# A change to a kernel

A Trainium2 kernel in raw Bass. Each change is traced through the code before it is run; then its result is given, and at the end why.

## The inputs

The reference program's inputs, by name, type and shape:

~~~text
L0_attn_hidden_states: float32 [4, 1024, 256]
L0_attn_cons_vec: float32 [16]
L0_attn_Wq: float32 [256, 256]
L0_attn_bq: float32 [256]
L0_attn_Wk: float32 [256, 256]
L0_attn_bk: float32 [256]
L0_attn_Wv: float32 [256, 256]
L0_attn_bv: float32 [256]
L0_attn_cg_W: float32 [256, 16]
L0_attn_cg_b: float32 [16]
L0_attn_am_W: float32 [16, 16]
L0_attn_am_b: float32 [16]
L0_attn_ca_Win: float32 [256, 768]
L0_attn_ca_bin: float32 [768]
L0_attn_ca_Wout: float32 [256, 256]
L0_attn_ca_bout: float32 [256]
L0_attn_mc_Win: float32 [256, 768]
L0_attn_mc_bin: float32 [768]
L0_attn_mc_Wout: float32 [256, 256]
L0_attn_mc_bout: float32 [256]
L0_attn_Wo: float32 [256, 256]
L0_attn_bo: float32 [256]
L0_ffn_router_w: float32 [256, 8]
L0_ffn_router_b: float32 [8]
L0_ffn_we_gate: float32 [8, 256, 256]
L0_ffn_we_up: float32 [8, 256, 256]
L0_ffn_we_down: float32 [8, 256, 256]
L1_attn_Wq: float32 [256, 256]
L1_attn_Wk: float32 [256, 256]
L1_attn_Wv: float32 [256, 256]
L1_attn_Wo: float32 [256, 256]
L1_attn_alpha_raw: float32 [1, 16, 1, 1]
L1_attn_beta_raw: float32 [1, 16, 1, 1]
L1_ffn_gate_w: float32 [16, 256]
L1_ffn_Wg: float32 [16, 1024, 256]
L1_ffn_Wu: float32 [16, 1024, 256]
L1_ffn_Wd: float32 [16, 256, 1024]
L1_ffn_Sg: float32 [512, 256]
L1_ffn_Su: float32 [512, 256]
L1_ffn_Sd: float32 [256, 512]
~~~

## The kernel

This version passes the check below. Parts that the changes do not touch are left out, as marked.

~~~python
import concourse.bass as bass
from concourse import mybir
from contextlib import ExitStack
F32 = mybir.dt.float32
BF16 = mybir.dt.bfloat16
I32 = mybir.dt.int32
ALU = mybir.AluOpType
ACT = mybir.ActivationFunctionType
AX = mybir.AxisListType
P = 128
B, T, D = 4, 1024, 256
N = B * T
KD = D // P
CH = 512
NCH = N // CH
TT = CH // P
H16, HD16 = 16, 16
H64, HD64 = 4, 64
NT32 = N // P
NE8 = 8
# ... lines 21 to 29 left out
        self.sem, self.names, self.n, self.at = sem, list(names), len(names), 0
        self.index = {x: k for k, x in enumerate(self.names)}
    def start(self, eng):
        eng.sem_inc(self.sem, self.n)
    def value(self, i, name, back=0):
        return (i + (1 - back)) * self.n + (self.index[name] + 1)
    def wait(self, eng, i, name, back=0, alone=False):
# ... lines 37 to 47 left out
        self.at = (self.at + 1) % self.n
class Count:
    def __init__(self, sem):
        self.sem, self.base = sem, 0
    def wait(self, eng, value):
        eng.wait_ge(self.sem, self.base + value)
    def up(self, ins, by=1):
        return ins.then_inc(self.sem, by)
    def start(self, eng, by):
        eng.sem_inc(self.sem, by)
class Moves:
    def __init__(self, sem, n=1, credit=1):
        self.sem, self.n, self.credit = sem, n, credit
    def start(self, eng):
        eng.sem_inc(self.sem, 16 * self.n)
    def wait(self, eng, i, back=0):
# ... lines 64 to 68 left out
        self.sem, self.passed, self.at = sem, passed, 0
# ... lines 70 to 75 left out
    def wait(self, eng, name, alone=False):
# ... lines 77 to 81 left out
        self.nc, self.ctx, self.name = nc, ctx, name
        self.passed, self.lent, self.sems = scr["passed"], scr["lent"], []
    def sb(self, name, shape, dt=F32):
        return self.ctx.enter_context(self.nc.sbuf_tensor(f"{self.name}_{name}", shape, dt))
# ... lines 86 to 89 left out
    def sem(self, name):
        sem = self.lent["free"].pop(0) if self.lent["free"] else self.kept(name)
        self.sems.append(sem)
        return sem
# ... lines 94 to 98 left out
        numbers = sorted(x.num for x in self.sems)
# ... lines 100 to 109 left out
def rows(w):
    return w.rearrange("(k p) n -> p k n", p=P)
def column(v):
    return v.rearrange("(k p) -> p k", p=P)
# ... lines 114 to 117 left out
def load_all(eng, pairs, sem):
    for dst, src in pairs:
        eng.dma_start(dst, src, allow_slow_non_contiguous=True).then_inc(sem, 16)
    return 16 * len(pairs)
def fill_identity(nc, pool, ident, made, before=0):
# ... lines 123 to 128 left out
    for c, part in enumerate(parts):
        steps.done(nc.vector.tensor_copy(part, last), (*job, "part", c))
# ... lines 131 to 142 left out
def project_hidden(nc, io, scr):
    with ExitStack() as ctx:
        st = Stage(nc, ctx, "proj", scr)
        T_KINDS = ("mod", "q", "k", "q2", "k2")
        PARTS = {"q": 3, "k": 3}
        WHOLE = ("q2", "k2")
        w = {x: st.sb("w_" + x, [P, KD, D]) for x in T_KINDS}
        wv = st.sb("wv", [P, KD, 2 * D])
        bias = {x: st.sb("b_" + x, [P, KD]) for x in (*PARTS, *WHOLE)}
# ... lines 152 to 158 left out
        part = {x: st.sb(x + "_part", [P, KD, n, CH], BF16) for x, n in PARTS.items()}
# ... lines 160 to 172 left out
        act_s = st.steps("act", [x for x in jobs if x[1] in on_act])
        dve_s = st.steps("dve", dve_names)
# ... lines 175 to 178 left out
        s_w, s_modps, s_modb = st.sem("weights"), st.sem("modps"), st.sem("modb")
        block = st.block()
        ca, cab = io["L0_attn_ca_Win"], io["L0_attn_ca_bin"]
        weights = [(w["q"][:], rows(io["L0_attn_Wq"])), (w["k"][:], rows(io["L0_attn_Wk"])), (w["mod"][:], rows(io["cg_W16"])),
# ... lines 183 to 192 left out
        def _(sp):
# ... lines 194 to 196 left out
            with sp.Fori(0, NCH // 2) as i:
                for j in range(2):
                    here = slice(j * CH, (j + 1) * CH)
# ... lines 200 to 214 left out
        def _(pe):
            pe.wait_ge(s_w, 16 * len(weights))
# ... lines 217 to 235 left out
        def _(act):
            act.wait_ge(s_modb, 2)
            act_s.start(act)
            with act.Fori(0, NCH // 2) as i:
                for n, job in enumerate(jobs):
# ... lines 241 to 247 left out
                    elif kind in WHOLE:
                        if m == 0:
                            stored[kind, j].wait(act, i, back=1)
                        ins = nc.scalar.activation(whole[kind][j][:, m, :], bank[n % BANKS][:], ACT.Identity,
                                                   bias=bias[kind][:, m:m + 1])
                    else:
                        dve_s.wait(act, i, split_names((1 - j, kind, m), PARTS[kind])[-1], back=1 - j)
                        ins = nc.scalar.activation(full[kind][:, m, :], bank[n % BANKS][:], ACT.Identity,
                                                   bias=bias[kind][:, m:m + 1])
                    act_s.done(ins, job)
        @block.vector
        def _(dve):
            dve.wait_ge(s_w, 16 * len(weights))
# ... lines 261 to 267 left out
            with dve.Fori(0, NCH // 2) as i:
                for n, job in enumerate(jobs):
# ... lines 270 to 280 left out
                    elif kind == "v":
                        mm.wait(dve, i, job)
                        heads = lambda a: a.rearrange("p (h c) -> p h c", c=HD16)
# ... lines 284 to 296 left out
def quad_attention(nc, scr, name, parts_q, parts_k, v, out):
    GROUPS, KT, HALF, Q = H16, T // P, 2, 4
# ... lines 299 to 304 left out
    with ExitStack() as ctx:
        st = Stage(nc, ctx, name, scr)
        SLOTS, NPROBS, RING = 3, 4, 3
        qs = [st.sb(f"q{s}", [P, Q, T], BF16) for s in range(SLOTS)]
        ks = [st.sb(f"k{s}", [P, Q, T], BF16) for s in range(SLOTS)]
        vs = [st.sb(f"v{s}", [P, KT, Q, 32]) for s in range(SLOTS)]
        ident = st.sb("ident", [P, P], BF16)
# ... lines 312 to 323 left out
        s_made, s_set = st.sem("made"), st.sem("set")
        s_const = [st.sem(f"const{s}") for s in range(SLOTS)]
        s_load = [st.sem(f"load{s}") for s in range(SLOTS)]
# ... lines 327 to 334 left out
        NL = 25
# ... lines 336 to 338 left out
        for m in range(AHEAD):
            users += [("max", 4 * m + x) for x in range(4)] + [("turn", 0)] * (m == KT + 1)
# ... lines 341 to 343 left out
        bank_of = {x: n % RING for n, x in enumerate(users)}
# ... lines 345 to 360 stand in the diff
            def store(h):
                sp.wait_ge(s_res, h + 1)
                g = h // 2
                for j in range(Q):
                    sp.dma_start(out[g * 64 + j * HD16:g * 64 + (j + 1) * HD16, h % 2 * CH:(h % 2 + 1) * CH], res[h % 2][32 * j:32 * j + HD16, :])\
# ... lines 366 to 368 left out
            for g in range(GROUPS):
                store(2 * g)
                if g + SLOTS < GROUPS:
                    sp.wait_ge(s_val, (g + 1) * HALF * KT)
# ... lines 373 to 377 left out
        def _(pe):
# ... lines 379 to 382 left out
            def maxima(m, pair):
                g, h, half, x = split(m)
                s, t, keys = g % SLOTS, half * TT + x // 2, x % 2
                if m % 16 == 0 and pair == 0:
                    pe.wait_ge(s_load[s], (g // SLOTS + 1) * 16 * NL)
                for j in (2 * pair, 2 * pair + 1):
                    ring_free(("max", 4 * m + j))
                    nc.tensor.matmul(ring[bank_of["max", 4 * m + j]][:], qs[s][first(j), place(j), t * P:(t + 1) * P],
                                     ks[s][first(j), place(j), keys * CH:(keys + 1) * CH], start=True, stop=True).then_inc(s_max, 1)
# ... lines 392 to 439 left out
        def _(act):
# ... lines 441 to 445 left out
            def acc_out(h):
                act.wait_ge(s_val, (h + 1) * KT)
# ... lines 448 to 453 stand in the diff
                if t == 1 and h:
# ... lines 455 to 464 left out
        def _(dve):
# ... lines 466 to 474 left out
            def make_shift(h):
                dve.wait_ge(s_red, (h + 1) * 4 * KT)
                if h >= 2:
                    dve.wait_ge(s_turn, h - 1)
                to = shift[h % 2][:].rearrange("p t (e c) -> p t e c", e=2)[:, :, :, 32:36].rearrange("p t e (j c) -> p t e j c", c=2)
# ... lines 480 to 482 left out
                V.tensor_copy(to[:, :, :, :, 0], least[h % 2][:]).then_inc(s_low, 1)
                dve.wait_ge(s_low, 2 * h + 2)
                V.tensor_tensor(to[:, :, :, :, 1], least[h % 2][:], to[:, :, :, :, 0], ALU.subtract).then_inc(s_shift, 1)
# ... lines 486 to 504 left out
        def _(pool):
# ... lines 506 to 523 left out
            def place_shift(h):
                g, s, cols = h // 2, h // 2 % SLOTS, slice(h % 2 * CH, (h % 2 + 1) * CH)
                pool.wait_ge(s_copied, h + 1)
                for e, r in ((1, slice(32, 64)), (0, slice(96, 128))):
                    pool.dma_start(qs[s][r, 2 * e:2 * e + 2, cols], turned[h % 2][r, :].unsqueeze(1).broadcast_to([32, 2, CH])).then_inc(s_placed[h % 2], 16)
            place_shift(0)
            place_shift(1)
            for h in range(HALVES):
# ... lines 532 to 534 left out
                pool.dma_start(scr["sums"].rearrange("(j c) -> j c", c=CH), got[h % 2][HD16:P:32, :]).then_inc(s_gone, 16)
# ... lines 536 to 544 left out
                for j in range(Q):
                    pool.dma_start(inv[32 * j:32 * j + HD16, :], scr["turned"][j * CH:(j + 1) * CH].unsqueeze(0).broadcast_to([HD16, CH])).then_inc(s_inv, 16)
# ... lines 547 to 550 left out
def pair_attention(nc, scr, name, q, k, v, out):
    PAIRS, KT, HALF = B * 2, T // P, 2
# ... lines 553 to 556 left out
    heads = ((0, slice(0, 64)), (1, slice(64, 128)))
    with ExitStack() as ctx:
        st = Stage(nc, ctx, name, scr)
        SLOTS = 3
        qs = [st.sb(f"q{s}", [P, T]) for s in range(SLOTS)]
        ks = [st.sb(f"k{s}", [P, T]) for s in range(SLOTS)]
        vs = [st.sb(f"v{s}", [P, KT, P]) for s in range(SLOTS)]
        SPLITS = 2
        part = {x: [st.sb(f"{x}{s}", [P, T], BF16) for s in range(SPLITS)] for x in ("qh", "ql", "kh", "kl")}
        ident = st.sb("ident", [P, P], BF16)
# ... lines 567 to 579 left out
        maxima_at = lambda m: early[m % 3] if m < AHEAD else sm
# ... lines 581 to 586 stand in the diff
        s_sc, s_exp, s_val = st.sem("scored"), st.sem("exped"), st.sem("values_done")
        s_add, s_tot, s_sum = st.sem("probs_added"), st.sem("totalled"), st.sem("sums_out")
# ... lines 589 to 599 stand in the diff
        @block.sync
        def _(sp):
            for p in range(PAIRS):
# ... lines 603 to 610 stand in the diff
                        store(sp, g)
# ... lines 612 to 616 left out
        def _(pe):
# ... lines 618 to 624 stand in the diff
                elif m >= 3:
                    pe.wait_ge(s_red, m - 2)
                if m < AHEAD:
                    pairs = [(qs[s], ks[s])]
                else:
                    x = {y: part[y][p % SPLITS] for y in part}
# ... lines 631 to 648 left out
            def scores(u):
# ... lines 650 to 659 left out
                for a, r in heads:
                    last = nc.tensor.matmul(sc[u % 2][:, a, :], ones16[r, :], shiftT[g % 2][r, :], start=False, stop=True)
                last.then_inc(s_sc, 1)
            def values(u):
                p, g, h, t = unit(u)
# ... lines 665 to 670 stand in the diff
            def sum_keys(g):
                pe.wait_ge(s_add, (g + 1) * (KT - 1))
# ... lines 673 to 675 left out
                for a, r in heads:
# ... lines 677 to 698 left out
        def _(act):
            def place_shift(g):
                act.wait_ge(s_turn, g + 1)
                if g >= 2:
                    act.wait_ge(s_sc, (g - 1) * KT)
# ... lines 704 to 709 left out
            def acc_out(g):
                act.wait_ge(s_val, (g + 1) * KT)
# ... lines 712 to 714 left out
            def high_part(p, x, of):
# ... lines 716 to 718 left out
                nc.scalar.activation(part[x][p % SPLITS][:], of[p % SLOTS][:], ACT.Copy).then_inc(s_high, 1)
# ... lines 720 to 722 left out
            for u in range(UNITS):
# ... lines 724 to 730 left out
                if u >= NPROBS:
                    act.wait_ge(s_val, u - NPROBS + 1)
                    before = u - NPROBS
                    act.wait_ge(s_add, before // KT * (KT - 1) + max(before % KT, 1))
# ... lines 735 to 744 left out
        def _(dve):
# ... lines 746 to 755 left out
            def make_shift(g):
                dve.wait_ge(s_red, (g + 1) * KT)
                if g >= 2:
                    dve.wait_ge(s_turn, g - 1)
                to = shift[g % 2][:].rearrange("p t (a c) -> p t a c", a=2)
# ... lines 761 to 763 left out
                V.tensor_tensor(to[:, :, :, 1], least[g % 2][:], to[:, :, :, 0], ALU.subtract).then_inc(s_shift, 1)
# ... lines 765 to 771 left out
            def low_part(p, x, of, high, n):
                dve.wait_ge(s_high, 2 * p + n)
                V.tensor_tensor(part[x][p % SPLITS][:], of[p % SLOTS][:], part[high][p % SPLITS][:], ALU.subtract).then_inc(s_rest, 1)
# ... lines 775 to 798 left out
        def _(pool):
# ... lines 800 to 807 left out
            for u in range(UNITS):
# ... lines 809 to 814 left out
                elif t:
                    pool.wait_ge(s_add, g * (KT - 1) + t - 1)
# ... lines 817 to 820 left out
def mix_and_project(nc, io, scr):
    with ExitStack() as ctx:
        st = Stage(nc, ctx, "mix", scr)
        WHOLE = ("q", "k")
        w = {x: st.sb("w_" + x, [P, KD, D]) for x in ("mix", "q", "k", "v")}
        bias = {x: st.sb("b_" + x, [P, KD]) for x in ("mix", "q", "k")}
        bv, b_scaled = st.sb("bv", [P, D]), st.sb("b_scaled", [P, KD])
        plain = [st.sb(f"plain{j}", [P, KD, CH]) for j in range(2)]
        causal = [st.sb(f"causal{j}", [P, KD, CH]) for j in range(2)]
        share = st.sb("share", [P, KD, CH])
        mixed = [st.sb(f"mixed{j}", [P, KD, CH]) for j in range(2)]
# ... lines 832 to 841 left out
        act_s = st.steps("act", [x for x in jobs if x[1] != "v"])
        dve_s = st.steps("dve", dve_names)
        emptied = lambda job: dve_s if job[1] == "v" else act_s
# ... lines 845 to 860 stand in the diff
            with sp.Fori(0, B) as i:
                for j in range(2):
                    here = slice(j * CH, (j + 1) * CH)
                    dve_s.wait(sp, i, (j, "mix", KD - 1), alone=True)
                    stored["mix"].done(sp.dma_start(rows(scr["mixed"][bass.ds(i * D, D), here]), mixed[j][:]))
# ... lines 866 to 873 left out
        def _(pool):
            with pool.Fori(0, B) as i:
                for j in range(2):
                    here = slice(j * CH, (j + 1) * CH)
                    dve_s.wait(pool, i, (j, "mix", KD - 1), back=1)
                    loaded[j].done(pool.dma_start(causal[j][:], rows(scr["ctx2"][bass.ds(i * D, D), here])))
# ... lines 880 to 893 stand in the diff
                    for kd in range(KD):
                        if kind == "v":
                            lhs, rhs, out = mixed[j][:, kd, m * P:(m + 1) * P], w["v"][:, kd, :], bank[n % BANKS][:, 0:D]
                        else:
                            lhs, out = w[kind][:, kd, m * P:(m + 1) * P], bank[n % BANKS][:]
                            rhs = (causal if kind == "mix" else mixed)[j][:, kd, :]
                        last = nc.tensor.matmul(out, lhs, rhs, start=(kd == 0), stop=(kd == KD - 1))
# ... lines 901 to 908 stand in the diff
                    if kind == "v":
                        continue
                    mm.wait(act, i, job)
                    if kind == "mix":
                        dve_s.wait(act, i, (1 - j, "mix", m), back=1 - j)
# ... lines 914 to 927 stand in the diff
                    if kind == "mix":
# ... lines 929 to 933 left out
                        dve_s.done(nc.vector.scalar_tensor_tensor(mixed[j][:, m, :], plain[j][:, m, :], 1.0 - CAUSAL_W, share[:, m, :],
# ... lines 935 to 940 stand in the diff
def norm_names(j, tiles=TT):
    return [(j, "stats", t) for t in range(tiles)] + [(j, "aggr", t) for t in range(tiles)] + [(j, "eps"), (j, "inverse")]\
        + [(j, "normed", t) for t in range(tiles)]
def norm_start(nc, dve, dve_s, i, j, y, stats, mv, var, tiles=TT, summed=True):
# ... lines 945 to 953 left out
def norm_end(nc, dve, dve_s, act_s, i, j, y, mv, std, inv, out, tiles=TT):
# ... lines 955 to 960 left out
def meta_output(nc, io, scr):
    with ExitStack() as ctx:
        st = Stage(nc, ctx, "close", scr)
        w = {x: st.sb("w_" + x, [P, KD, D]) for x in ("mix", "out")}
        b_mix, b_scaled, b_out = st.sb("b_mix", [P, KD]), st.sb("b_scaled", [P, KD]), st.sb("b_out", [P, D])
        ident, wr = st.sb("ident", [P, P]), st.sb("wr", [P, KD, NE8])
        two = lambda n, s: [st.sb(f"{n}{j}", s) for j in range(2)]
        plain, meta, x, mixed = two("plain", [P, KD, CH]), two("meta", [P, KD, CH]), two("x", [P, TT, D]), two("mixed", [P, KD, CH])
# ... lines 969 to 988 left out
        mm, act_s, dve_s = order("mm", mm_names), order("act", act_names), order("dve", dve_names)
# ... lines 990 to 1015 stand in the diff
                    load(k + 2)
# ... lines 1017 to 1029 left out
                    pool_s.done(nc.gpsimd.tensor_tensor(xb[k % 2][:, t, :], x[k % 2][:, t, :], b_out[:], ALU.add), ("xb", k, t))
# ... lines 1031 to 1037 stand in the diff
                    for kd in range(KD):
                        last = nc.tensor.matmul(bank_mix[m][:], w["mix"][:, kd, m * P:(m + 1) * P], meta[k % 2][:, kd, :], start=(kd == 0), stop=(kd == KD - 1))
                    mm.done(last, ("mix", k, m))
            def route(k):
                act_s.wait(pe, ("turn", k, KD - 1))
                dve_s.wait(pe, ("summed", min(k + 1, NCH - 1), 0))
                for t in range(TT):
                    for kd in range(KD):
                        last = nc.tensor.matmul(bank_out[0][:, t * NE8:(t + 1) * NE8], newT[k % 2][:, kd, t * P:(t + 1) * P], wr[:, kd, :],
                                                start=(kd == 0), stop=(kd == KD - 1))
                mm.done(last, ("router", k))
            pe.wait_ge(s_mix, 32)
# ... lines 1050 to 1056 stand in the diff
                    if k:
# ... lines 1058 to 1060 left out
                    for kd in range(KD):
                        last = nc.tensor.matmul(bank_out[t][:, 0:D], mixed[k % 2][:, kd, t * P:(t + 1) * P], w["out"][:, kd, :], start=(kd == 0), stop=(kd == KD - 1))
# ... lines 1063 to 1076 left out
        def _(act):
# ... lines 1078 to 1087 left out
            act.wait_ge(s_b, 1)
# ... lines 1089 to 1103 left out
        def _(dve):
            V = nc.vector
            def mix(k):
                for m in range(KD):
                    act_s.wait(dve, ("mix", k, m))
                    if k >= 2:
                        mm.wait(dve, ("out", k - 2, TT - 1))
# ... lines 1111 to 1117 stand in the diff
                for t in range(TT):
# ... lines 1119 to 1133 left out
                    mm.wait(dve, ("turn", k - 2, KD - 1))
# ... lines 1135 to 1141 stand in the diff
        if bank_of(jobs[m]) == bank_of(jobs[n]):
            return jobs[m], 0
    return next(jobs[m] for m in range(len(jobs) - 1, -1, -1) if bank_of(jobs[m]) == bank_of(jobs[n])), 1
def routed_experts(nc, io, scr):
    E, W = NE8, 2 * D
    NONE = 3e38
    G8 = 16
# ... lines 1149 to 1155 stand in the diff
        logit, eq, rank, sel1, sel2, rest, place = (full(n) for n in ("logit", "eq", "rank", "sel1", "sel2", "rest", "place"))
# ... lines 1157 to 1160 left out
        cnt, tiles, begin = (st.sb(n, [P, E]) for n in ("cnt", "tiles", "begin"))
        end = [st.sb(f"end{k}", [P, E]) for k in range(4)]
# ... lines 1163 to 1173 left out
        g0, late, g1, free, to = slot("g0"), slot("late"), slot("g1"), slot("free"), slot("to")
# ... lines 1175 to 1181 left out
        pre = plan[:, 0:NT32 * E].rearrange("p (t e) -> p t e", e=E)
        slots = plan[:, NT32 * E:NT32 * E + 2 * NTILES].rearrange("p (v n) -> p v n", v=2)
# ... lines 1184 to 1190 stand in the diff
        s_sc = [st.kept(f"scattered{k}") for k in range(YB)]
        s_tx, s_xT, s_gu, s_sil, s_h = (st.sem(n) for n in ("x_turned", "xT_ready", "up_done", "silu_ready", "h_ready"))
        s_th, s_hT, s_d, s_y = (st.sem(n) for n in ("h_turned", "hT_ready", "down_done", "y_ready"))
        block = st.block()
# ... lines 1195 to 1201 stand in the diff
                sp.dma_start(wd[:, :, e, :], rows(io["L0_ffn_we_down"][e])).then_inc(s_w, 16)
# ... lines 1203 to 1206 left out
        def _(pool):
            G = nc.gpsimd
            iota = lambda out, pattern, base, mult: G.iota(out, pattern=pattern, base=base, channel_multiplier=mult, allow_small_or_imprecise_dtypes=True)
            iota(first[:], [[-1, E]], E, 0).then_inc(s_made, 1)
# ... lines 1211 to 1239 left out
        def _(pe):
# ... lines 1241 to 1285 left out
            pe.wait_ge(s_w, 16 * 3 * E)
# ... lines 1287 to 1330 left out
        def _(dve):
            V, tt = nc.vector, nc.vector.tensor_tensor
            n = [0]
            def step(ins):
                n[0] += 1
                ins.then_inc(c_, 1)
# ... lines 1337 to 1343 stand in the diff
            step(tt(eq[:], logit[:], wide(m1[:]), ALU.is_equal))
# ... lines 1345 to 1406 left out
            V.tensor_copy(to_i[:], to[:]).then_inc(s_idx, 1)
# ... lines 1408 to 1422 left out
def add_routed(nc, io, scr):
    with ExitStack() as ctx:
        st = Stage(nc, ctx, "blend", scr)
        ident, shares = st.sb("ident", [P, P]), st.sb("shares", [P, 2, NT32])
        two = lambda n, s: [st.sb(f"{n}{j}", s) for j in range(2)]
        x, ya, yb, part, y, new = (two(n, [P, TT, D]) for n in ("x", "ya", "yb", "part", "y", "new"))
# ... lines 1429 to 1439 left out
        mm, dve_s = order("mm", turns), order("dve", dve_names)
        act_s = order("act", [x_ for k in CHUNKS for x_ in [("sqrt", k)] + turns[KD * k:KD * (k + 1)]])
        s_in, s_made = st.sem("in"), st.sem("made")
# ... lines 1443 to 1446 left out
        def _(sp):
            def load(k):
                if k >= 2:
                    dve_s.wait(sp, ("summed", k - 2, TT - 1))
                for to, from_ in ((ya, scr["y2"][0:N]), (x, scr["x1"]), (yb, scr["y2"][N:2 * N])):
                    sp.dma_start(to[k % 2][:], tokens(from_, k)).then_inc(s_loaded[k % 2], 16)
# ... lines 1453 to 1486 left out
        def _(dve):
# ... lines 1488 to 1505 left out
            dve.wait_ge(s_in, 16)
# ... lines 1507 to 1519 left out
HH = 2
HP = H16 // HH
# ... lines 1522 to 1528 left out
def memory_projections(nc, io, scr):
# ... lines 1530 to 1534 left out
    with ExitStack() as ctx:
        st = Stage(nc, ctx, "mproj", scr)
        wk, wq, wv = (st.sb(x, [P, KD, D]) for x in ("wk", "wq", "wv"))
        ident = st.sb("ident", [P, P])
# ... lines 1539 to 1607 left out
        mm, act_s, dve_s = order("mm", jobs), order("act", act_names), order("dve", dve_names)
        pool_s = order("pool", [("masked", g, t) for g in range(G) for t in range(TILES)])
        s_w, s_wide, s_made, s_share = (st.sem(n) for n in ("weights_k", "weights_v_q", "made", "share"))
# ... lines 1611 to 1614 left out
        weights = [(wk[:], rows(io["m_WkT"])), (raw[:], column(io["m_alpha16"])), (wv[:], rows(io["m_WvT"])), (wq[:], rows(io["m_WqT"]))]
# ... lines 1616 to 1826 left out
def memory_steps(nc, io, scr):
    MEM_W = 0.1
    SPC = C64 // SUB
    W = 32
    SLOTS, AHEAD = 4, 2
    ROUNDS = NC64 // SLOTS
    with ExitStack() as ctx:
        st = Stage(nc, ctx, "steps", scr)
# ... lines 1835 to 1841 left out
        ident = st.sb("ident", [P, P])
# ... lines 1843 to 1850 left out
        s_w, s_made, s_gate = (st.sem(n) for n in ("raw", "made", "gates"))
        s_blank, s_blank_v, s_blank_s = (st.sem(n) for n in ("products_blank", "values_blank", "keys_blank"))
        steps = [(j, u) for j in range(SLOTS) for u in range(SPC)]
        before = lambda j, u: (steps[steps.index((j, u)) - 1], (j, u) == (0, 0))
# ... lines 1855 to 1861 left out
        dve_s = st.steps("dve", dve_names)
        pool_s = st.steps("pool", [("v", *x) for x in steps])
        act_s = st.steps("act", [x for j in range(SLOTS) for x in (f"kT{j}", ("snap", j, 0), ("snap", j, 1))])
# ... lines 1865 to 1986 left out
        def _(dve):
# ... lines 1988 to 1996 left out
            V.tensor_copy(mask[:], blocks[:].unsqueeze(2).broadcast_to([P, HP, HD16])).then_inc(s_made, 1)
# ... lines 1998 to 2014 left out
class Tally:
    def __init__(self, sem, passed, credit=0):
        self.sem, self.passed, self.credit = sem, passed, credit
    def start(self, eng):
        eng.sem_inc(self.sem, self.credit)
    def done(self, ins):
        return ins.then_inc(self.sem, 1)
    def wait(self, eng, t, alone=False):
        if isinstance(t, int) and t + self.credit < 0:
            return
        eng.wait_ge(self.sem, t + (1 + self.credit))
        if alone:
            apart(eng, self.passed)
def chunk_attention(nc, io, scr):
# ... lines 2029 to 2032 left out
    PAIRS = H16 // 2
    with ExitStack() as ctx:
        st = Stage(nc, ctx, "chunk", scr)
        wo = st.sb("wo", [P, KD, D])
        ident, identb = st.sb("ident", [P, P]), st.sb("identb", [P, P], BF16)
# ... lines 2038 to 2062 left out
        pe_ctx = tally("pe_ctx", J)
# ... lines 2064 to 2067 left out
        pool_k = tally("pool_kexp", J)
        NL = 4
# ... lines 2070 to 2073 left out
        s_w, s_made, s_zero = st.sem("weights"), st.sem("made"), st.sem("zero")
        block = st.block()
        def iterations(eng, body, last=NI + 2):
# ... lines 2077 to 2086 left out
        def _(sp):
            load_all(sp, [(wo[:], rows(io["m_WoT"]))], s_w)
            AHEAD = 2
            def keys(b, n):
                t = b * (2 * J) + n
                pool_k.wait(sp, t - J, alone=True)
                k_loaded[n % J].done(sp.dma_start(kT[n % J][:], rows(scr["kT"])[:, :, bass.ds(t * P, P)]))
            def others(b, n):
                t, j = b * (2 * J) + n, n % J
                toks = bass.ds(t * P, P)
                pe_ctx.wait(sp, t - J, alone=True)
# ... lines 2098 to 2103 left out
            for n in range(2 * J):
                keys(0, n)
                if n >= AHEAD:
                    others(0, n - AHEAD)
            with sp.Fori(1, B) as b:
                for n in range(2 * J):
                    keys(b, n)
                    others(b - (n < AHEAD), (n - AHEAD) % (2 * J))
            for n in range(2 * J - AHEAD, 2 * J):
# ... lines 2113 to 2118 stand in the diff
            G.memset(causal[:], 0.0).then_inc(s_made, 1)
            for c in range(2):
                pool.wait_ge(s_made, 6 + c)
# ... lines 2122 to 2128 stand in the diff
                        t = i * J + j
# ... lines 2130 to 2135 left out
                        pool_k.done(ins)
# ... lines 2137 to 2146 stand in the diff
                    if live(at, j, 0):
                        sc = scores[j % 2]
                        loaded[j].wait(pe, i)
                        pool_k.wait(pe, t)
# ... lines 2151 to 2198 left out
        def _(act):
# ... lines 2200 to 2202 left out
            def body(i, b, ii, at):
                g = i - 2
                for j in range(J):
                    t = i * J + j
                    if live(at, j, 1):
                        pe_turn.wait(act, t - 1)
                        pe_ctx.wait(act, t - 3)
# ... lines 2210 to 2213 left out
                    if live(at, j, 2):
                        pe_ctx.wait(act, t - 2)
# ... lines 2216 to 2243 left out
        def _(dve):
            V = nc.vector
            dve.wait_ge(s_made, 8)
            V.tensor_copy(identb[:], ident[:]).then_inc(s_made, 1)
# ... lines 2248 to 2252 left out
            heads = lambda a: a[:].unsqueeze(2).broadcast_to([P, H16, C64])
# ... lines 2254 to 2294 left out
NE = 16
FE = 4 * D
FS = 2 * D
# ... lines 2298 to 2301 left out
    sb = lambda n, shape, dt=F32: ctx.enter_context(nc.sbuf_tensor(n, shape, dt))
    scr["chosen"], scr["chosen_w"] = sb("chosen_rows", [P, NE, CT], I32), sb("chosen_weights", [P, NE, CT])
    scr["first"] = [sb("first_wg", [P, KD, FE]), sb("first_wu", [P, KD, FE]), sb("first_wd", [P, FE // P, D])]
def load_first_expert(sp, io, scr, sem):
    for to, name in zip(scr["first"], ("x_WgT", "x_WuT", "x_WdT")):
        sp.dma_start(to[:], rows(io[name][0])).then_inc(sem, 16)
def shared_expert_and_choice(nc, io, scr):
    F = NT * NE
    VALS = 5
    FT = FS // P
# ... lines 2312 to 2315 left out
    with ExitStack() as ctx:
        st = Stage(nc, ctx, "choose", scr)
# ... lines 2318 to 2329 left out
        part = [full(f"part{c}", BF16) for c in range(3)]
# ... lines 2331 to 2342 left out
        wg, wu, wd, wr = st.sb("wg", [P, KD, FS]), st.sb("wu", [P, KD, FS]), st.sb("wd", [P, FT, D]), st.sb("wr", [P, KD, NE])
# ... lines 2344 to 2347 left out
        mm, act_s = st.steps("mm_shared", JOBS), st.steps("act_shared", JOBS)
        pool_s = st.steps("pool_shared", [("h", f) for f in range(FT)] + [("y", t) for t in range(TT)])
        loaded, stored = st.moves("loaded_x"), st.moves("stored_y")
        s_w, s_xT, s_router = st.sem("weights"), st.sem("loaded_xT"), st.sem("router")
        two_before = lambda kind, m, n: ((kind, (m - 2) % n), m < 2)
        c_ = st.sem("chain")
        s_first, s_made, s_mm, s_ex = st.sem("first_expert"), st.sem("made"), st.sem("mm"), st.sem("ex")
# ... lines 2355 to 2553 left out
def chosen_experts(nc, io, scr):
    FT = FE // P
    with ExitStack() as ctx:
        st = Stage(nc, ctx, "expert", scr)
        first = scr["first"]
        wg, wu, wd = [first[0], st.sb("wg1", [P, KD, FE])], [first[1], st.sb("wu1", [P, KD, FE])], [first[2], st.sb("wd1", [P, FT, D])]
        ident = st.sb("ident", [P, P])
# ... lines 2561 to 2572 left out
        FIRST = turns(0) + start_of(0)
# ... lines 2574 to 2582 left out
        act_s = st.steps("act", [x for x in jobs if x[1] in ("g", "turn")])
        dve_s = st.steps("dve", [x for x in jobs if x[1] in ("u", "d")])
# ... lines 2585 to 2590 left out
        s_made = st.sem("made")
# ... lines 2592 to 2601 left out
            def load(i, j):
                e = bass.ds(2 * i + j, 1)
                mm.wait(sp, i, (j, "u", FT - 1), back=1)
                loaded[j].done(sp.dma_start(wg[j][:], io["x_WgT"][e].rearrange("e (k p) n -> p (e k) n", p=P)))
                loaded[j].done(sp.dma_start(wu[j][:], io["x_WuT"][e].rearrange("e (k p) n -> p (e k) n", p=P)))
                mm.wait(sp, i, (j, "d", CT - 1), back=1)
                loaded[j].done(sp.dma_start(wd[j][:], io["x_WdT"][e].rearrange("e (k p) n -> p (e k) n", p=P)))
# ... lines 2609 to 2756 left out
        st = Stage(nc, ctx, "final", scr)
# ... lines 2758 to 2763 left out
        dve_s = st.steps("dve", [x for j in range(2) for x in (*norm_names(j)[:2 * TT], (j, "eps"), (j, "inverse"), (j, "shift"))])
        act_s = st.steps("act", [(j, x) for j in range(2) for x in ("sqrt", "normed")])
# ... lines 2766 to 2807 left out
def build(nc, io):
# ... lines 2809 to 2811 left out
    scr = {n + "_part": d(n + "_part", (c, *by_head), BF16) for n, c in (("q", 3), ("k", 3))}
# ... lines 2813 to 2819 left out
    scr |= {"turned": d("turned", (4 * CH,)), "sums": d("sums", (4 * CH,))}
# ... lines 2821 to 2826 stand in the diff
    pair_attention(nc, scr, "causal", scr["q2"], scr["k2"], scr["v2"], scr["ctx2"])
    mix_and_project(nc, io, scr)
    pair_attention(nc, scr, "meta", scr["q3"], scr["k3"], scr["v3"], scr["ctx3"])
    meta_output(nc, io, scr)
    routed_experts(nc, io, scr)
    with ExitStack() as held:
        scr["xT"] = [held.enter_context(nc.sbuf_tensor(f"x2_turned{g}", [P, KD, GROUP], F32)) for g in range(N // GROUP)]
# ... lines 2834 to 2842 left out
def kernel(**inputs):
# ... lines 2844 to 2865 left out
    io = {n: nc.dram_tensor(n, v.shape, mybir.dt.from_np(v.dtype), kind="ExternalInput").ap() for n, v in arrays.items()}
    io["out"] = nc.dram_tensor("out", (N, D), F32, kind="ExternalOutput").ap()
# ... lines 2868 to 2870 left out
~~~

## The check

Each version is built for the chip and then run in the instruction-level simulator with its race detector on. The run must end, and the outputs must be finite and agree with the reference within bounds. A version can fail by a data race, a semaphore race, a deadlock, NaN or inf, wrong values, a read of memory that it has not written, or a refusal by the build. The simulator fills memory that was never written with NaN and refuses most reads of bytes that still belong to an earlier tile.

## Change 1, to the kernel above

~~~diff
--- before.py
+++ after.py
@@ -345,16 +345,20 @@
         bank_before = {x: users[n - RING] for n, x in enumerate(users) if n >= RING}
         def stored(eng, h):
             eng.wait_ge(s_st[h % 2], 16 * Q * (h // 2 + 1))
+        def load_heads(eng, to, parts, numbers, g):
+            s, r = g % SLOTS, slice(g * 64, (g + 1) * 64)
+            for e in range(2):
+                rows_at = (0, 16, 32, 48, 64, 80) if e == 0 else (64, 80, 96, 112, 0, 16)
+                for at, n in zip(rows_at, numbers):
+                    heads = parts[n, r, :].rearrange("(jj e r) n -> e r jj n", e=2, r=HD16)[e]
+                    eng.dma_start(to[s][at:at + HD16, 2 * e:2 * e + 2, :], heads).then_inc(s_load[s], 16)
         @block.sync
         def _(sp):
             def load(g):
-                s, r = g % SLOTS, slice(g * 64, (g + 1) * 64)
-                heads = lambda a, part, e: a[part, r, :].rearrange("(jj e r) n -> e r jj n", e=2, r=HD16)[e]
-                for e in range(2):
-                    rows_at = (0, 16, 32, 48, 64, 80) if e == 0 else (64, 80, 96, 112, 0, 16)
-                    for at, kp, qp in zip(rows_at, (0, 0, 0, 1, 1, 2), (0, 1, 2, 0, 1, 0)):
-                        sp.dma_start(ks[s][at:at + HD16, 2 * e:2 * e + 2, :], heads(parts_k, kp, e)).then_inc(s_load[s], 16)
-                        sp.dma_start(qs[s][at:at + HD16, 2 * e:2 * e + 2, :], heads(parts_q, qp, e)).then_inc(s_load[s], 16)
+                s = g % SLOTS
+                load_heads(sp, ks, parts_k, (0, 0, 0, 1, 1, 2), g)
+                if g:
+                    load_heads(sp, qs, parts_q, (0, 1, 2, 0, 1, 0), g)
                 b, x = g // 4, g % 4
                 sp.dma_start(vs[s][:].rearrange("p t j c -> p t (j c)"), v[b * T:(b + 1) * T, x * P:(x + 1) * P].rearrange("(t p) c -> p t c", p=P))\
                     .then_inc(s_load[s], 16)
@@ -448,6 +452,7 @@
                 if h >= 2:
                     act.wait_ge(s_res, h - 1)
                 nc.scalar.activation(got[h % 2][:], acc[:], ACT.Copy).then_inc(s_got, 1)
+            load_heads(act, qs, parts_q, (0, 1, 2, 0, 1, 0), 0)
             copy_shift(0)
             for u in range(UNITS):
                 g, h, half, t = split(u)
@@ -581,6 +586,7 @@
         acc, aux = st.ps("acc", [P, CH]), st.ps("aux", [P, CH])
         s_made, s_set = st.sem("made"), st.sem("set")
         s_load = [st.sem(f"load{s}") for s in range(SLOTS)]
+        s_keys, s_queries = st.sem("first_keys"), st.sem("first_queries")
         s_max, s_red, s_low, s_shift = st.sem("maxima_scored"), st.sem("reduced"), st.sem("lowest"), st.sem("shift_ready")
         s_turn, s_placed = st.sem("shift_turned"), st.sem("shift_placed")
         s_high, s_rest = st.sem("high_parts"), st.sem("low_parts")
@@ -589,11 +595,16 @@
         s_got, s_inv, s_res, s_st = st.sem("acc_out"), st.sem("inverted"), st.sem("normed"), [st.sem(f"stored{s}") for s in range(2)]
         block = st.block()
         NL = 3
+        FIRST = 16
         PIECES = 4
         unit = lambda u: (u // 16, u // KT, u // KT % HALF, u % KT)
         split_at = lambda p: 1 if p < 2 else KT * HALF * (p - 2) + 8
         def loaded(eng, p):
-            eng.wait_ge(s_load[p % SLOTS], (p // SLOTS + 1) * 16 * NL)
+            if p == 0:
+                eng.wait_ge(s_keys, 16)
+                eng.wait_ge(s_queries, 16 * HALF)
+            else:
+                eng.wait_ge(s_load[p % SLOTS], p // SLOTS * 16 * NL + (FIRST if p % SLOTS == 0 else 16 * NL))
         def store(sp, g):
             sp.wait_ge(s_res, g + 1)
             sp.dma_start(out[g // 2 * P:(g // 2 + 1) * P, g % 2 * CH:(g % 2 + 1) * CH], res[g % 2][:]).then_inc(s_st[g % 2], 16)
@@ -603,8 +614,13 @@
                 s, r = p % SLOTS, slice(p * P, (p + 1) * P)
                 if p >= SLOTS:
                     sp.wait_ge(s_val, (p - SLOTS + 1) * 16)
-                sp.dma_start(qs[s][:], q[r, :]).then_inc(s_load[s], 16)
-                sp.dma_start(ks[s][:], k[r, :]).then_inc(s_load[s], 16)
+                if p:
+                    sp.dma_start(qs[s][:], q[r, :]).then_inc(s_load[s], 16)
+                    sp.dma_start(ks[s][:], k[r, :]).then_inc(s_load[s], 16)
+                else:
+                    sp.dma_start(ks[s][:], k[r, :]).then_inc(s_keys, 16)
+                    for h in range(HALF):
+                        sp.dma_start(qs[s][:, h * CH:(h + 1) * CH], q[r, h * CH:(h + 1) * CH]).then_inc(s_queries, 16)
                 sp.dma_start(vs[s][:], v[p // 2 * T:(p // 2 + 1) * T, p % 2 * P:(p % 2 + 1) * P].rearrange("(t p) c -> p t c", p=P)).then_inc(s_load[s], 16)
                 if p >= SLOTS:
                     for g in (2 * (p - SLOTS), 2 * (p - SLOTS) + 1):
@@ -618,7 +634,12 @@
             def maxima(m):
                 p, g, h, x = unit(m)
                 s, t, half = p % SLOTS, h * TT + x // 2, x % 2
-                if m % 16 == 0:
+                if m == 0:
+                    pe.wait_ge(s_keys, 16)
+                    pe.wait_ge(s_queries, 16)
+                elif m == KT:
+                    pe.wait_ge(s_queries, 16 * HALF)
+                elif m % 16 == 0:
                     loaded(pe, p)
                 if m > AHEAD:
                     pe.wait_ge(s_red, m)
@@ -665,6 +686,8 @@
                 pe.wait_ge(s_exp, u + 1)
                 if t == 0 and g:
                     pe.wait_ge(s_got, g)
+                if u == 0:
+                    pe.wait_ge(s_load[0], 16)
                 for a, r in heads:
                     last = nc.tensor.matmul(acc[r, :], vs[p % SLOTS][:, t, r], probs[u % NPROBS][:, a, :], start=(t == 0), stop=(t == KT - 1))
                 last.then_inc(s_val, 1)
@@ -845,16 +868,18 @@
         loaded = [st.moves(f"loaded{j}", 2, credit=0, kept=True) for j in range(2)]
         stored = {"v": st.moves("stored_v"), "mix": st.moves("stored_mix", 1)}
         stored |= {(x, j): st.moves(f"stored_{x}{j}") for x in WHOLE for j in range(2)}
-        s_w, s_b = st.sem("weights"), st.sem("bias")
+        s_first, s_w, s_b = st.sem("weights_mix"), st.sem("weights"), st.sem("bias")
         block = st.block()
         win, bin_ = io["L0_attn_mc_Win"], io["L0_attn_mc_bin"]
-        weights = [(w["mix"][:], rows(io["L0_attn_ca_Wout"])), (w["q"][:], rows(win)[:, :, 0:D]), (w["k"][:], rows(win)[:, :, D:2 * D]),
-                   (w["v"][:], rows(win)[:, :, 2 * D:3 * D]), (bias["mix"][:], column(io["L0_attn_ca_bout"])),
+        first_weights = [(w["mix"][:], rows(io["L0_attn_ca_Wout"])), (bias["mix"][:], column(io["L0_attn_ca_bout"]))]
+        weights = [(w["q"][:], rows(win)[:, :, 0:D]), (w["k"][:], rows(win)[:, :, D:2 * D]),
+                   (w["v"][:], rows(win)[:, :, 2 * D:3 * D]),
                    (bias["q"][:], column(bin_[0:D])), (bias["k"][:], column(bin_[D:2 * D])),
                    (bv[:], bin_[2 * D:3 * D].partition_broadcast(P))]
         LAST = kinds[-1]
         @block.sync
         def _(sp):
+            load_all(sp, first_weights, s_first)
             load_all(sp, weights, s_w)
             for s in stored.values():
                 s.start(sp)
@@ -880,14 +905,15 @@
                     loaded[j].done(pool.dma_start(plain[j][:], rows(scr["ctx1"][bass.ds(i * D, D), here])))
         @block.tensor
         def _(pe):
-            pe.wait_ge(s_w, 16 * len(weights))
             mm.start(pe)
+            pe.wait_ge(s_first, 32)
             with pe.Fori(0, B) as i:
                 for n, job in enumerate(jobs):
                     j, kind, m = job
                     if (kind, m) == ("mix", 0):
                         loaded[j].wait(pe, i)
                     if (kind, m) == ("q", 0):
+                        pe.wait_ge(s_w, 16 * len(weights))
                         dve_s.wait(pe, i, (j, "mix", KD - 1))
                     before, back = bank_before(jobs, BANKS, n)
                     emptied(before).wait(pe, i, before, back)
@@ -901,8 +927,8 @@
                     mm.done(last, job)
         @block.scalar
         def _(act):
+            act_s.start(act)
             act.wait_ge(s_b, 1)
-            act_s.start(act)
             with act.Fori(0, B) as i:
                 for n, job in enumerate(jobs):
                     j, kind, m = job
@@ -914,14 +940,15 @@
                         ins = nc.scalar.activation(share[:, m, :], bank[n % BANKS][:], ACT.Identity, bias=b_scaled[:, m:m + 1], scale=CAUSAL_W)
                     else:
                         if m == 0:
+                            act.wait_ge(s_w, 16 * len(weights))
                             stored[kind, j].wait(act, i, back=1)
                         ins = nc.scalar.activation(whole[kind][j][:, m, :], bank[n % BANKS][:], ACT.Identity, bias=bias[kind][:, m:m + 1])
                     act_s.done(ins, job)
         @block.vector
         def _(dve):
-            dve.wait_ge(s_w, 16 * len(weights))
+            dve_s.start(dve)
+            dve.wait_ge(s_first, 32)
             nc.vector.tensor_scalar(b_scaled[:], bias["mix"][:], CAUSAL_W, None, ALU.mult).then_inc(s_b, 1)
-            dve_s.start(dve)
             with dve.Fori(0, B) as i:
                 for n, job in enumerate(jobs):
                     j, kind, m = job
@@ -935,6 +962,7 @@
                                                                   ALU.mult, ALU.add), job)
                     elif kind == "v":
                         if m == 0:
+                            dve.wait_ge(s_w, 16 * len(weights))
                             stored["v"].wait(dve, 2 * i + j, back=1)
                         mm.wait(dve, i, job)
                         dve_s.done(nc.vector.tensor_tensor(v[:, m, :], bank[n % BANKS][:, 0:D], bv[:], ALU.add), job)
@@ -990,26 +1018,31 @@
         pool_s = order("pool", [("xb", k, t) for k in CHUNKS for t in range(TT)])
         s_mix, s_out, s_wr, s_bias, s_made, s_b = (st.sem(n) for n in ("weights_mix", "weights_out", "weights_router", "bias_out", "made", "bias_scaled"))
         s_in = [st.sem(f"loaded{j}") for j in range(2)]
+        s_plain = [st.sem(f"loaded_plain{j}") for j in range(2)]
         s_x = [st.sem(f"loaded_x{j}") for j in range(2)]
         s_st = [st.sem(f"stored{j}") for j in range(2)]
         block = st.block()
         @block.sync
         def _(sp):
-            def load(k):
+            def load(k, which="all"):
                 i, here, j = k // 2, slice(k % 2 * CH, (k % 2 + 1) * CH), k % 2
                 if k >= 2:
                     mm.wait(sp, ("mix", k - 2, KD - 1))
                     dve_s.wait(sp, ("mix", k - 2, KD - 1))
-                sp.dma_start(meta[j][:], rows(scr["ctx3"][i * D:(i + 1) * D, here])).then_inc(s_in[j], 16)
-                sp.dma_start(plain[j][:], rows(scr["mixed"][i * D:(i + 1) * D, here])).then_inc(s_in[j], 16)
+                if which != "others":
+                    sp.dma_start(meta[j][:], rows(scr["ctx3"][i * D:(i + 1) * D, here])).then_inc(s_in[j], 16)
+                if which == "meta":
+                    return
+                sp.dma_start(plain[j][:], rows(scr["mixed"][i * D:(i + 1) * D, here])).then_inc(s_plain[j], 16)
                 if k >= 2:
                     pool_s.wait(sp, ("xb", k - 2, TT - 1))
                 sp.dma_start(x[j][:], io["hidden"][k * CH:(k + 1) * CH, :].rearrange("(t p) n -> p t n", p=P)).then_inc(s_x[j], 16)
+            load(0, "meta")
             load_all(sp, [(w["mix"][:], rows(io["L0_attn_mc_Wout"])), (b_mix[:], column(io["L0_attn_mc_bout"]))], s_mix)
-            load(0)
+            load(0, "others")
             load_all(sp, [(w["out"][:], rows(io["L0_attn_Wo"]))], s_out)
             load_all(sp, [(b_out[:], io["L0_attn_bo"].partition_broadcast(P))], s_bias)
-            load_all(sp, [(wr[:], rows(io["L0_ffn_router_w"]))], s_wr)
+            load_all(sp, [(wr[:], rows(io["L0_ffn_router_w"])), (scr["br"][:], io["L0_ffn_router_b"].partition_broadcast(P))], s_wr)
             load(1)
             for k in CHUNKS:
                 if k + 2 < NCH:
@@ -1031,7 +1064,7 @@
         @block.tensor
         def _(pe):
             def mix(k):
-                pe.wait_ge(s_in[k % 2], 32 * (k // 2 + 1))
+                pe.wait_ge(s_in[k % 2], 16 * (k // 2 + 1))
                 for m in range(KD):
                     if k:
                         act_s.wait(pe, ("mix", k - 1, m))
@@ -1050,7 +1083,7 @@
             mix(0)
             pe.wait_ge(s_out, 16)
             pe.wait_ge(s_made, 2)
-            pe.wait_ge(s_wr, 16)
+            pe.wait_ge(s_wr, 32)
             for k in CHUNKS:
                 dve_s.wait(pe, ("mix", k, KD - 1))
                 for t in range(TT):
@@ -1111,7 +1144,7 @@
                     dve_s.done(V.scalar_tensor_tensor(mixed[k % 2][:, m, :], plain[k % 2][:, m, :], 1.0 - META_W, share[:, m, :], ALU.mult, ALU.add), ("mix", k, m))
             dve.wait_ge(s_mix, 32)
             V.tensor_scalar(b_scaled[:], b_mix[:], META_W, None, ALU.mult).then_inc(s_b, 1)
-            dve.wait_ge(s_in[0], 32)
+            dve.wait_ge(s_plain[0], 16)
             mix(0)
             for k in CHUNKS:
                 j = k % 2
@@ -1135,7 +1168,7 @@
                 for t in range(TT):
                     dve_s.done(V.tensor_scalar(new[j][:, t, :], y[j][:, t, :], mv[j][:, t, 0:1], inv[j][:, t:t + 1], ALU.subtract, ALU.mult), ("normed", k, t))
                 if k + 1 < NCH:
-                    dve.wait_ge(s_in[(k + 1) % 2], 32 * ((k + 1) // 2 + 1))
+                    dve.wait_ge(s_plain[(k + 1) % 2], 16 * ((k + 1) // 2 + 1))
                     mix(k + 1)
 def user_before(jobs, bank_of, n):
     for m in range(n - 1, -1, -1):
@@ -1149,7 +1182,7 @@
     with ExitStack() as ctx:
         st = Stage(nc, ctx, "top2", scr)
         wgu, wd = st.sb("wgu", [P, KD, E, W]), st.sb("wd", [P, KD, E, D])
-        br, ident = st.sb("br", [P, E]), st.sb("ident", [P, P])
+        br, ident = scr["br"], st.sb("ident", [P, P])
         full = lambda n, dt=F32: st.sb(n, [P, NT32, E], dt)
         each = lambda n, dt=F32: st.sb(n, [P, 2, NT32], dt)
         first = st.sb("first", [P, E])
@@ -1184,7 +1217,7 @@
         total = plan[:, CH - E:CH]
         xps, ups, yps = ([st.ps(f"{n}{k}", [P, CH]) for k in range(2)] for n in ("xps", "ups", "yps"))
         hps = st.ps("hps", [P, CH])
-        s_in, s_w, s_made, c_ = st.sem("in"), st.sem("weights"), st.sem("made"), st.sem("chain")
+        s_w, s_made, c_ = st.sem("weights"), st.sem("made"), st.sem("chain")
         s_diff, s_ex, s_sel, s_pre, s_shares = (st.sem(n) for n in ("diff", "ex", "selected", "counted", "shares_ready"))
         s_hot, s_used, s_idx, s_owner, s_st = (st.sem(n) for n in ("hot_ready", "hot_used", "rows_known", "owners_known", "stored"))
         s_xg = [st.kept(f"gathered{k}") for k in range(XG)]
@@ -1195,7 +1228,6 @@
         MADE = 13
         @block.sync
         def _(sp):
-            load_all(sp, [(br[:], io["L0_ffn_router_b"].partition_broadcast(P))], s_in)
             for e in range(E):
                 sp.dma_start(wgu[:, :, e, 0:D], rows(io["L0_ffn_we_gate"][e])).then_inc(s_w, 16)
                 sp.dma_start(wgu[:, :, e, D:W], rows(io["L0_ffn_we_up"][e])).then_inc(s_w, 16)
@@ -1337,7 +1369,6 @@
                 dve.wait_ge(c_, n[0])
             wide = lambda a: a.unsqueeze(2).broadcast_to([P, NT32, E])
             by_expert = lambda a: a.unsqueeze(1).broadcast_to([P, NT32, E])
-            dve.wait_ge(s_in, 16)
             dve.wait_ge(s_made, MADE - 3)
             step(tt(logit[:], scr["logits"][:, TT:, :], by_expert(br[:]), ALU.add))
             step(V.tensor_reduce(m1[:], logit[:], AX.X, ALU.max))
@@ -2113,6 +2144,7 @@
                 others(B - 1, n)
         @block.gpsimd
         def _(pool):
+            pool_k.start(pool)
             fill_identity(nc, pool, ident[:], s_made)
             G = nc.gpsimd
             fill_blocks(nc, pool, blocks[:], s_made, 2)
@@ -2122,7 +2154,6 @@
                 half = causal[c * C64:(c + 1) * C64, :]
                 G.affine_select(out=half, in_=half, compare_op=ALU.is_ge, fill=NEG, base=0, pattern=[[-1, C64]], channel_multiplier=1).then_inc(s_made, 1)
             pool.wait_ge(s_made, 8)
-            pool_k.start(pool)
             def body(i, b, ii, at):
                 for j in range(J):
                     if live(at, j, 0):
@@ -2137,10 +2168,10 @@
             iterations(pool, body)
         @block.tensor
         def _(pe):
+            pe_ctx.start(pe)
             pe.wait_ge(s_w, 16)
             pe.wait_ge(s_made, 10)
             pe.wait_ge(s_zero, 1)
-            pe_ctx.start(pe)
             def body(i, b, ii, at):
                 for j in range(J):
                     t = i * J + j
@@ -2821,6 +2852,7 @@
     ctx = ExitStack()
     passed = ctx.enter_context(nc.semaphore("passed"))
     scr |= {"passed": passed, "lent": {"free": [], "resting": []}}
+    scr["br"] = ctx.enter_context(nc.sbuf_tensor("router_bias", [P, NE8], F32))
     scr["logits"] = ctx.enter_context(nc.sbuf_tensor("router_logits", [P, NT32 + TT, NE8], F32))
     project_hidden(nc, io, scr)
     quad_attention(nc, scr, "modulated", scr["q_part"], scr["k_part"], scr["v1"], scr["ctx1"])
~~~

### Trace

1. The hunks in order.
 - Quad: `load_heads` replaces the body of `load(g)`. Group 0's `qs[0]` moves to the scalar queue; `s_load[0]` is the semaphore.
 - Pair: new `s_keys` and `s_queries`, `FIRST = 16`, a new `loaded`, q of pair 0 loaded in two halves, new waits in `maxima`, and `u == 0` in `values`.
 - Mix: `s_first` is split from `s_w`, waits on `s_w` move inside the loops, and the starts move up.
 - Meta: `s_plain[j]` is split from `s_in[j]`, `load` takes `which`, and the router bias goes to `scr["br"]` under `s_wr`.
 - Routed: `br = scr["br"]`; `s_in` and its load and wait go.
 - Chunk: `pool_k.start` and `pe_ctx.start` move up.
 - Build: `router_bias`, 8 fp32 = 32 bytes per partition.

2. Quad counts. `load_heads` issues 2 x 6 = 12 DMAs per tensor. For g = 0, SP issues 12 for keys and 1 for v, and ACT issues 12 for queries: 25, equal to `NL = 25`. PE waits for (0 + 1) * 16 * 25 = 400. For g = 3 on slot 0 the total is 800, its own 400 all from SP and behind `sp.wait_ge(s_val, ...)`. Can two issuing queues spoil the count on `s_load[0]`? No: only the full 400 is waited for, and nothing beyond it is issued until the group is used.

3. Quad rows. The old zip gave key parts (0,0,0,1,1,2) and query parts (0,1,2,0,1,0) at the same `rows_at`; the new calls keep both tuples and the same slices. Can ACT block on itself? `load_heads(act, ...)` precedes `copy_shift(0)`, so the queries are issued before ACT waits for anything derived from the maxima. The DMA is a plain same-dtype copy, and the Trainium skill's DMA page allows ACT to issue those on HWDGE. The lines of ACT before that call, 441 to 445, are left out.

4. Pair, the count on `s_load`. Pair 0 adds only v to slot 0: 16. Pair 3 adds 48, making 64; `loaded` asks 1 * 48 + 16 = 64. Pair 6 reaches 112; it asks 96 + 16 = 112. Slot 1: pair 1 has 48, pair 4 has 96, pair 7 has 144, asked as 0 + 48, 48 + 48, 96 + 48. Slot 2 is alike, for pairs 2 and 5. These agree. `values(0)` waits `s_load[0]` at 16, the v DMA alone; pair 3's loads sit behind `s_val` reaching 16, which follows `values(0)`. That wait is met by one DMA only.

5. Pair, the first queries. SP runs for p = 0:
 `sp.dma_start(ks[s][:], k[r, :]).then_inc(s_keys, 16)`
 and then for h = 0 and 1:
 `sp.dma_start(qs[s][:, h * CH:(h + 1) * CH], ...).then_inc(s_queries, 16)`.
 No wait stands between h = 0 and h = 1. Half 0 writes columns 0 to 511 of `qs[0]`, half 1 columns 512 to 1023, and both raise `s_queries`. It can stand at 32 when both have landed.

6. The readers. `maxima(0)` does `pe.wait_ge(s_keys, 16)` and `pe.wait_ge(s_queries, 16)`. It has h = 0, x = 0, t = 0, so it reads `qs[0]` inside the first half. Does 16 on `s_queries` prove that half 0 has landed? The 16 of each of these two DMAs is made of separate increments by the engines it uses. With 128 partitions each half runs on 16 engines, one increment each. With both in flight, 15 engines may have finished half 0 and one of them half 1 too: 15 + 1 = 16, while the last engine's share of half 0 is unwritten. Wait 16 passes, and the matmul reads 8 partitions too early.

7. Could queue order close it? The Trainium skill's DMA page says completion is not FIFO per issuing engine, and states this very case: two in-flight DMAs sharing one semaphore let a wait for the earlier one's count pass on the later one's early completions. So SP's issue order closes nothing. Could `s_keys` close it? It covers only `ks[0]`. Could another wait before m = 0 cover the queries? `if m == 0` is the first branch in `maxima`, and the setup waits on the PE are left out; one that covered both halves first would leave the split wait idle. The printed `elif m == KT: pe.wait_ge(s_queries, 16 * HALF)` shows that 32 is first meant to be required at m = 8. The wait at 16 can be met by different increments.

8. The other readers of pair 0. `loaded(eng, 0)` asks keys 16 and queries 32, the full total, so a reader that goes through it is sound. At m = 8 PE asks 32, which covers t = 4 onward. Only the wait at 16 is short.

9. Mix. `first_weights` has 2 entries, 32, asked by PE and DVE. `weights` now has 6, so 96, and it is asked in full at `("q", 0)` on PE, at m == 0 of q and k on ACT, and at m == 0 of v on DVE. Who reads `bias["mix"]`? The `b_scaled` instruction, after 32; ACT reads `b_scaled` after `s_b` 1. The starts are moved before the waits on their own engine, and each counts only credits that the first trips consume. This closes.

10. Meta. SP issues meta 0 on `s_in[0]` and plain 0 on `s_plain[0]`. Load 2 waits for mm and dve of mix 0 before issuing, so the next 16 on either semaphore follows the reader. PE asks 16 * (k // 2 + 1) on `s_in`; DVE asks 16 for k = 0 and the same formula afterwards on `s_plain`. For k = 7 both ask 64, four loads of 16. `load(0, "meta")` and `load(0, "others")` together issue each tensor once. Does the DVE lose cover of `meta`? Its `mix` reads `plain` and `share`, and the share comes through `act_s`. Closed.

11. Router bias. `scr["br"]` is written under `s_wr`, 2 DMAs, and PE asks 32 before its chunks, so the bytes land inside the meta stage; `routed_experts` is a later stage. The tensor is allocated before the stages and outlives them. `s_in` is gone there, and the printed uses of it are gone too. Its 32 bytes are small.

12. Chunk. `pool_k.start` and `pe_ctx.start` release SP loads into stage buffers earlier. Can the loads overwrite something being initialised? The printed Pool setup writes `ident`, `blocks` and `causal`, not `kT`. PE still waits `s_made` 10 and `s_zero` 1 before its body. The targets of `s_zero` are left out; nothing printed makes them load targets.

13. Weighing. The one fault that follows from printed lines is the split wait of step 6, which comes early in the first causal pair. It concerns the meaning of the semaphore: `pe.wait_ge(s_queries, 16)` while two unordered DMAs can each supply increments. The early read of `qs[0]` is its consequence, so a race report about the semaphore is likelier than one about the data or values. The forecast is a failure by a semaphore race.

Verdict before the run: it fails with a semaphore race (chance of passing: 7 in 100).

### Result

The version failed with a semaphore race.

~~~text
SemaphoreRace: PE (I-11343) waits for semaphore $109 proj_stored_q20 >= 16, which can be met by SP (I-11274) (incremented it to 16) and also by SP (I-11275) (incremented it to 32): on hardware the wait may pass after either.
~~~

## Trying a fix

Step 6 found this: PE I-11343 is the wait for 16 on $109, lent here as `s_queries`; SP I-11274 and I-11275 are the query halves. The repair can count them apart. Half 0 can join `s_keys`, awaited at 32, without another semaphore.

~~~diff
--- before.py
+++ after.py
@@ -602,6 +602,6 @@
         def loaded(eng, p):
             if p == 0:
-                eng.wait_ge(s_keys, 16)
-                eng.wait_ge(s_queries, 16 * HALF)
+                eng.wait_ge(s_keys, 16 * 2)
+                eng.wait_ge(s_queries, 16)
             else:
                 eng.wait_ge(s_load[p % SLOTS], p // SLOTS * 16 * NL + (FIRST if p % SLOTS == 0 else 16 * NL))
@@ -621,5 +621,5 @@
                     sp.dma_start(ks[s][:], k[r, :]).then_inc(s_keys, 16)
                     for h in range(HALF):
-                        sp.dma_start(qs[s][:, h * CH:(h + 1) * CH], q[r, h * CH:(h + 1) * CH]).then_inc(s_queries, 16)
+                        sp.dma_start(qs[s][:, h * CH:(h + 1) * CH], q[r, h * CH:(h + 1) * CH]).then_inc((s_keys, s_queries)[h], 16)
                 sp.dma_start(vs[s][:], v[p // 2 * T:(p // 2 + 1) * T, p % 2 * P:(p % 2 + 1) * P].rearrange("(t p) c -> p t c", p=P)).then_inc(s_load[s], 16)
                 if p >= SLOTS:
@@ -636,8 +636,7 @@
                 s, t, half = p % SLOTS, h * TT + x // 2, x % 2
                 if m == 0:
-                    pe.wait_ge(s_keys, 16)
+                    pe.wait_ge(s_keys, 16 * 2)
+                elif m == KT:
                     pe.wait_ge(s_queries, 16)
-                elif m == KT:
-                    pe.wait_ge(s_queries, 16 * HALF)
                 elif m % 16 == 0:
                     loaded(pe, p)
~~~

`s_keys` receives 32 in all, from the keys and query half 0, and every wait on it asks 32. `s_queries` receives 16 from half 1 alone, and every wait asks 16. No wait asks a partial count, and on the PE half 1 is still first required at m = 8. SBUF and the number of semaphores stay as they were. The remaining risk is a second fault in a later stage, which the first may have hidden; the printed counts there close, so a pass is likely. Chance of passing: 87 in 100.

The patched version passed the check.

The run confirms that counting query half 0 with the keys and half 1 alone removes the reported race, and that no other fault showed in this check; the patched version was not run on a chip. The patch cures the fault. PE needs both keys and half 0 at `m == 0` anyway, so the split at m = 8 is kept and nothing is given up. The patch shows no second place to mend.

## Why change 1 failed

The deciding rule comes from the message and, for hardware, from the Trainium skill's DMA page: engines finish independently, and with two DMAs in flight on one semaphore the earlier count can pass before the earlier data is whole. Before the change, the printed wait in `loaded` asked for the slot's full `16 * NL` = 48. On a chip. A chip could thus read unwritten queries in the first maxima. Harm on a chip: not run.

The trace in hindsight. The forecast before the first run was right. Step 6 decided it and holds; step 7, which ruled out issue order as a cover, holds too. Steps 3, 7 and 12 leaned in part on left-out lines: ACT's opening in the quad stage, PE's setup in the pair stage and the targets of `s_zero`. The patched version keeps the two-queue query load, the `s_first`, `s_plain` and `scr["br"]` changes and the moved starts, so the doubts of steps 3 and 12 close for this check. The message itself closes that of step 7, since no left-out wait covered the wait at 16. That settles nothing about a chip. The trace named no second fault, and the run of the patched version showed none.

To carry over. When a load is split so that a reader may start after its first part, check that no wait asks for only part of what the DMAs on its semaphore can raise, unless the increments it does not count are ordered after the wait or after the increments it counts; with neither order, a wait for 16 of a possible 32 on a shared one does not say which DMA landed.
